# A change to a kernel

A Trainium2 kernel in raw Bass. Each change is traced through the code before it is run; then its result is given, and at the end why.

## The inputs

From the reference program:

~~~python
kernel_name = 'mk_prb_d1_jaxref_r4_c3cc49'
_drawn_inputs = setup_inputs
def setup_inputs(seed: int=0):
    np.random.seed(seed)
    _w = jnp.asarray
    def _L0_attn_setup():
        import jax, jax.numpy as jnp
        import numpy as np
        N_HEAD = 16
        N_EMBED = 512
        N_BLOCK = 512
        THETA = 10000.0
        def _rope_cos_sin(n_head, head_dim):
            freqs = THETA ** (-(jnp.arange(0, head_dim, 2, dtype=jnp.float32) / head_dim))
            t = jnp.arange(n_head, dtype=jnp.float32)
            ang = jnp.outer(t, freqs)
            return (jnp.cos(ang)[None, :, None, :], jnp.sin(ang)[None, :, None, :])
        def _apply_rope(x, cos, sin):
            B, H, T, hd = x.shape
            xp = x.reshape(B, H, T, hd // 2, 2)
            a, b = (xp[..., 0], xp[..., 1])
            out = jnp.stack([a * cos - b * sin, a * sin + b * cos], axis=-1)
            return out.reshape(B, H, T, hd)
        key = jax.random.key(seed)
        ks = jax.random.split(key, 5)
        E = N_EMBED
        x = jax.random.normal(ks[0], (2, 512, E), dtype=jnp.float32)
        s = 1.0 / np.sqrt(E)
        w_attn = jax.random.normal(ks[1], (E, 3 * E), dtype=jnp.float32) * s
        b_attn = jnp.zeros((3 * E,), dtype=jnp.float32)
        w_proj = jax.random.normal(ks[2], (E, E), dtype=jnp.float32) * s
        b_proj = jnp.zeros((E,), dtype=jnp.float32)
        return {'x': x, 'w_attn': w_attn, 'b_attn': b_attn, 'w_proj': w_proj, 'b_proj': b_proj}
    _L0_attn_in = _L0_attn_setup()
    def _L0_ffn_setup():
        import jax, jax.numpy as jnp
        import numpy as np
        TOP_K = 2
        key = jax.random.key(seed)
        k1, k2, k3, k4 = jax.random.split(key, 4)
        B, S, H, I, E = (2, 256, 512, 352, 8)
        hidden_states = jax.random.normal(k1, (B, S, H), dtype=jnp.float32)
        gate_w = jax.random.normal(k2, (E, H), dtype=jnp.float32) * (1.0 / np.sqrt(H))
        w1 = jax.random.normal(k3, (E, 2 * I, H), dtype=jnp.float32) * (1.0 / np.sqrt(H))
        w2 = jax.random.normal(k4, (E, H, I), dtype=jnp.float32) * (1.0 / np.sqrt(I))
        return {'hidden_states': hidden_states, 'gate_w': gate_w, 'w1': w1, 'w2': w2}
    _L0_ffn_in = _L0_ffn_setup()
    _d = {'L0_attn_x': _L0_attn_in['x'], 'L0_attn_w_attn': _L0_attn_in['w_attn'], 'L0_attn_b_attn': _L0_attn_in['b_attn'], 'L0_attn_w_proj': _L0_attn_in['w_proj'], 'L0_attn_b_proj': _L0_attn_in['b_proj'], 'L0_ffn_gate_w': _L0_ffn_in['gate_w'], 'L0_ffn_w1': _L0_ffn_in['w1'], 'L0_ffn_w2': _L0_ffn_in['w2']}
    _x0 = _d['L0_attn_x']
    _d['L0_attn_x'] = jax.random.normal(jax.random.fold_in(jax.random.key(seed), 1), (2, 1024, 512), dtype=_x0.dtype)
    del _x0
    return _d
def setup_inputs(seed=0):
    import zlib
    import numpy as np
    out = dict(_drawn_inputs(seed))
    spreads = {'L0_attn_b_attn': (0.0, 0.8), 'L0_attn_b_proj': (0.0, 0.1)}
    factors = {}
    for name, (base, spread) in spreads.items():
        noise = np.random.default_rng([zlib.crc32(name.encode()), seed]).standard_normal(out[name].shape)
        drawn = base * np.exp(spread * noise) if base else spread * noise
        out[name] = jnp.asarray(drawn.astype(out[name].dtype))
    for name, factor in factors.items():
        out[name] = (out[name] * factor).astype(out[name].dtype)
    return out
~~~

## The kernel

This version passes the check below. Parts that the changes do not touch are left out, as marked.

~~~python
import concourse.bass as bass
from concourse import mybir
from contextlib import ExitStack
F32 = mybir.dt.float32
F32R = mybir.dt.float32r
BF16 = mybir.dt.bfloat16
U32 = mybir.dt.uint32
I32 = mybir.dt.int32
ALU = mybir.AluOpType
ACT = mybir.ActivationFunctionType
AX = mybir.AxisListType
P = 128
B, S, D = 2, 1024, 512
T = B * S
H, HD = 16, 32
DK = D // P
CH = 512
NCH = T // CH
TPC = CH // P
NT = T // P
E, I, TOPK = 8, 352, 2
HG = P // HD
NG = H // HG
QK_TILES = 2 * NG
EPS = 1e-5
# ... lines 26 to 31 stand in the diff
class Memory:
    def __init__(self, nc, ctx):
        self.nc, self.ctx = nc, ctx
    def sbuf(self, name, shape, dtype):
        return self.ctx.enter_context(self.nc.sbuf_tensor(name, shape, dtype))
    def psum(self, name, shape, dtype=F32):
        return self.ctx.enter_context(self.nc.psum_tensor(name, shape, dtype))
    def sem(self, name):
        return self.ctx.enter_context(self.nc.semaphore(name))
def project_qkv(nc, keep, scratch, x, w_attn, bias_qk, bias_qk_pair, bias_v, gate_t, rope_cos, rope_sin,
                rope_cos_col, rope_sin_col):
    ctx = ExitStack()
    with ctx:
        m = Memory(nc, ctx)
        w_raw = m.sbuf("w_raw", [P, DK, 3 * D], F32)
        w_hi = m.sbuf("w_hi", [P, DK, 3 * D], F32R)
# ... lines 48 to 54 stand in the diff
        small = m.sbuf("small", [P, 8, QK_TILES], F32)
        bias_col, bias_pair, cos_col, sin_col, bias_rot, bias_tmp = (small[:, i, :] for i in range(6))
        bias_v_row = m.sbuf("bias_v_row", [P, D], F32)
        stats = m.sbuf("stats", [P, NT, 6], F32)
        mean_var = m.sbuf("mean_var", [P, NT, 2], F32)
        zeros = m.sbuf("zeros", [P, D], F32)
        eps = m.sbuf("eps", [P, 1], F32)
        root = m.sbuf("root", [P, NT], F32)
        newton = m.sbuf("newton", [P, NT], F32)
        rstd = m.sbuf("rstd", [P, NT], F32)
        shift = m.sbuf("shift", [P, TPC], F32)
        xt_hi = m.sbuf("xt_hi", [P, DK, CH], F32R)
        xt_lo = m.sbuf("xt_lo", [P, DK, CH], F32R)
        logits_t = m.sbuf("logits_t", [P, CH], F32)
        STG = 4
        st_hi = m.sbuf("st_hi", [P, STG, CH], F32R)
        st_lo = m.sbuf("st_lo", [P, STG, CH], F32R)
        st_v = m.sbuf("st_v", [P, TPC, D], F32)
        x_raw = keep["x_rows"]
        xn = m.sbuf("xn", [P, TPC, D], F32)
        ident, logits = m.sbuf("ident", [P, P], F32), keep["logits"]
        RING = 6
        banks = [m.psum(f"bank{i}", [P, CH]) for i in range(RING)]
        USES = DK + 1 + TPC + QK_TILES + 1
        U_GATE, U_V, U_QK, U_LT = DK, DK + 1, DK + 1 + TPC, DK + 1 + TPC + QK_TILES
        x_in = [m.sem(f"x_in{c}") for c in range(NCH)]
        w_in = [m.sem(f"w_in{i}") for i in range(3)]
        rope_in = m.sem("rope_in")
        small_in = m.sem("small_in")
        gate_in = m.sem("gate_in")
        chain = m.sem("dve_chain")
        stats_done = m.sem("stats_done")
        zeros_done = m.sem("zeros_done")
        cleared = m.sem("cleared")
        eps_done = m.sem("eps_done")
        root_done = m.sem("root_done")
        rstd_done = m.sem("rstd_done")
        shift_done = m.sem("shift_done")
        xn_done = m.sem("xn_done")
        pool_chain = m.sem("pool_chain")
# ... lines 95 to 100 stand in the diff
        hi_done = m.sem("hi_done")
        bank_free = m.sem("bank_free")
        xn_stored = m.sem("xn_stored")
        st_free = [m.sem(f"st_free{i}") for i in range(STG)]
        v_free = [m.sem(f"v_free{a}") for a in range(TPC)]
        st_ready = m.sem("st_ready")
        v_ready = m.sem("v_ready")
        w_view = w_attn.rearrange("(k p) n -> p k n", p=P)
        x_view = x.rearrange("b (c a p) d -> (b c) p a d", p=P, a=TPC)
# ... lines 110 to 115 stand in the diff
        def _(sp):
            sp.sem_inc(bank_free, 1)
            for s in st_free:
# ... lines 119 to 126 stand in the diff
                for a in range(TPC):
                    sp.wait_ge(v_ready, c * TPC + (a + 1))
                    sp.dma_start(v_view[:, bass.ds(c * TPC + a, 1), :], st_v[:, a:a + 1, :]).then_inc(v_free[a], 16)
                for i in range(QK_TILES):
                    sp.wait_ge(st_ready, c * QK_TILES + (i + 1))
                    sp.dma_start(qk_hi_view[i, :, bass.ds(c * CH, CH)], as_f32(st_hi[:, i % STG, :])).then_inc(st_free[i % STG], 16)
                    sp.dma_start(qk_lo_view[i, :, bass.ds(c * CH, CH)], as_f32(st_lo[:, i % STG, :])).then_inc(st_free[i % STG], 16)
            for s in st_free:
# ... lines 135 to 141 stand in the diff
            nc.gpsimd.memset(ident[:], 0.0).then_inc(pool_chain, 1)
# ... lines 143 to 176 stand in the diff
                pool.wait_ge(xn_stored, c * 16)
                for a in range(TPC):
                    t = c * TPC + a
                    nc.gpsimd.tensor_scalar(xn[:, a, :], x_raw[:, t, :], mean_var[:, t, 0:1], rstd[:, t:t + 1],
# ... lines 181 to 202 stand in the diff
            act.wait_ge(shift_done, 1)
# ... lines 204 to 224 stand in the diff
            def link(ins):
                n[0] += 1
                ins.then_inc(chain, 1)
                dve.wait_ge(chain, n[0])
            def invert(lo, hi, number):
                r, v, t = rstd[:, lo:hi], mean_var[:, lo:hi, 1], newton[:, lo:hi]
                dve.wait_ge(root_done, number)
                link(nc.vector.reciprocal(r, root[:, lo:hi]))
                link(nc.vector.tensor_tensor(t, r, r, ALU.mult))
                link(nc.vector.scalar_tensor_tensor(t, v, EPS, t, ALU.add, ALU.mult))
                link(nc.vector.tensor_scalar(t, t, -0.5, 1.5, ALU.mult, ALU.add))
                nc.vector.tensor_tensor(r, r, t, ALU.mult).then_inc(rstd_done, 1)
                dve.wait_ge(rstd_done, number)
# ... lines 238 to 244 stand in the diff
                link(last)
# ... lines 246 to 289 stand in the diff
                     + [(v_ready, TPC, a + 1) for a in range(TPC)]
                     + [(st_ready, QK_TILES, i + 1) for i in range(QK_TILES)] + [(bank_free, DK + 2, DK + 2)])
            def claim(c, u):
                if u >= RING:
                    sem, per, number = reads[u - RING]
                    pe.wait_ge(sem, c * per + number + (sem is bank_free))
                else:
                    pe.wait_ge(bank_free, c * (DK + 2) + 1)
            def split_product(out, a_hi, a_lo, b_hi, b_lo):
                for k in range(DK):
                    nc.tensor.matmul(out, a_hi(k), b_hi(k), start=(k == 0), stop=False)
                    nc.tensor.matmul(out, a_hi(k), b_lo(k), start=False, stop=False)
# ... lines 302 to 308 stand in the diff
                    claim(c, k)
                    for a in range(TPC):
# ... lines 311 to 320 stand in the diff
                    split_product(banks[u % RING][:], lambda k: xt_hi[:, k, a * P:(a + 1) * P],
                                  lambda k: xt_lo[:, k, a * P:(a + 1) * P], lambda k: w_hi[:, k, 2 * D:3 * D],
                                  lambda k: w_lo[:, k, 2 * D:3 * D]).then_inc(bank_full, 1)
                for i in range(QK_TILES):
                    u = U_QK + i
                    if i % NG == 0:
                        pe.wait_ge(wqk_done, i // NG + 1)
                    claim(c, u)
                    split_product(banks[u % RING][:], lambda k: w_hi[:, k, i * P:(i + 1) * P],
                                  lambda k: w_lo[:, k, i * P:(i + 1) * P], lambda k: xt_hi[:, k, :],
# ... lines 331 to 333 left out
                pe.wait_ge(bank_free, c * (DK + 2) + DK + 2)
                for a in range(TPC):
                    last = nc.tensor.transpose(banks[u % RING][:, a * P:(a + 1) * P], logits_t[:, a * P:(a + 1) * P], ident[:])
                last.then_inc(bank_full, 1)
def route(nc, m, keep, count_banks):
    rank_ps, total_ps = count_banks
    logits = keep["logits"]
    iota_e = m.sbuf("iota_e", [P, E], F32)
    iota_rows = m.sbuf("iota_rows", [P, NT], F32)
    iota_tile = m.sbuf("iota_tile", [1, SLOT_TILES], F32)
    before = m.sbuf("before", [P, P], BF16)
# ... lines 345 to 360 left out
    base = m.sbuf("base", [P, E], F32)
# ... lines 362 to 365 left out
    passed = m.sbuf("passed", [1, SLOT_TILES, E], F32)
    owner = m.sbuf("owner", [1, 2, SLOT_TILES], F32)
    consts, pool_chain = m.sem("consts_r"), m.sem("pool_chain_r")
    chain, shift_done, exp_done = m.sem("chain_r"), m.sem("shift_done_r"), m.sem("exp_done_r")
    both_done, counted = m.sem("both_done"), m.sem("counted")
    route_done = m.sem("route_done")
    def pool_part(pool):
# ... lines 373 to 376 left out
        nc.gpsimd.iota(iota_tile[:], pattern=[[1, SLOT_TILES]], base=0, channel_multiplier=0,
# ... lines 378 to 380 left out
        nc.gpsimd.memset(before[:], 0.0).then_inc(pool_chain, 1)
        pool.wait_ge(pool_chain, 1)
        nc.gpsimd.affine_select(out=before[:], in_=before[:], compare_op=ALU.is_ge, fill=1.0, base=0,
                                pattern=[[-1, P]], channel_multiplier=1).then_inc(consts, 1)
    def act_part(act):
        act.wait_ge(shift_done, 1)
# ... lines 387 to 393 left out
    def dve_part(dve):
# ... lines 395 to 399 left out
        V = nc.vector
        def per_tile(ap):
            return ap.unsqueeze(2).to_broadcast([P, NT, E])
        link(V.tensor_reduce(top1[:], logits[:], AX.X, ALU.max))
        V.tensor_tensor(shifted[:], logits[:], per_tile(top1[:]), ALU.subtract).then_inc(shift_done, 1)
        dve.wait_ge(exp_done, 1)
        link(V.tensor_reduce(denom[:, 0, :], expd[:], AX.X, ALU.add))
        link(V.reciprocal(denom[:, 1, :], denom[:, 0, :]))
        link(V.tensor_tensor(prob[:], expd[:], per_tile(denom[:, 1, :]), ALU.mult))
        for a in range(NT):
            last = V.max(best[:, a, :], prob[:, a, :])
        link(last)
        for a in range(NT):
            last = V.max_index(best_at[:, a, :], best[:, a, :], prob[:, a, :])
        link(last)
        link(V.tensor_copy(chosen[:], best_at[:, :, 0:TOPK]))
        dve.wait_ge(consts, 5)
        for j in range(TOPK):
            last = V.tensor_tensor(mask[:, j], iota_e[:].unsqueeze(1).to_broadcast([P, NT, E]),
                                   per_tile(chosen[:, :, j]), ALU.is_equal)
        link(last)
        V.tensor_tensor(both[:], mask[:, 0], mask[:, 1], ALU.add).then_inc(both_done, 1)
        link(V.tensor_tensor(pair_sum[:, 0, :], best[:, :, 0], best[:, :, 1], ALU.add))
        link(V.reciprocal(pair_sum[:, 1, :], pair_sum[:, 0, :]))
        for j in range(TOPK):
            V.tensor_tensor(keep["weight"][:, j, :], best[:, :, j], pair_sum[:, 1, :], ALU.mult)
# ... lines 426 to 428 left out
        for a in range(NT):
            link(V.tensor_tensor(prefix[:, a + 1, :], prefix[:, a, :], total[:, a, :], ALU.add))
        link(V.tensor_tensor(over[:], prefix[:, NT, :].unsqueeze(2).to_broadcast([P, E, NT]),
# ... lines 432 to 440 left out
        for j in range(TOPK):
            last = V.tensor_tensor(picked[:, j], mask[:, j], place[:], ALU.mult)
# ... lines 443 to 449 left out
        V.tensor_copy(keep["tile_expert"][:], owner[:, 1, :]).then_inc(route_done, 1)
    return pool_part, act_part, pe_part, dve_part, route_done
def experts(nc, keep, scratch, x, w_proj, b_proj, w1_t, w2_t):
    ctx = ExitStack()
    with ctx:
        m = Memory(nc, ctx)
        o_t, tile_expert = keep["o_t"], keep["tile_expert"]
# ... lines 457 to 472 left out
        ident_done, pool_chain = m.sem("ident3_done"), m.sem("pool_chain3")
# ... lines 474 to 480 left out
        turned, turned_read = m.sem("rows_turned"), m.sem("rows_t_done")
# ... lines 482 to 501 left out
        def _(sp):
# ... lines 503 to 512 left out
            def tile(i, r, half):
                if not early(i):
                    sp.wait_ge(turned, i - 1)
                sp.dma_start(rows[:, r:r + 1, :], in_rows[bass.ds(i, 1)].rearrange("a p d -> p a d")).then_inc(rows_in[r], 16)
# ... lines 517 to 520 left out
        def _(pool):
            nc.gpsimd.memset(ident[:], 0.0).then_inc(pool_chain, 1)
            pool.wait_ge(pool_chain, 1)
# ... lines 524 to 526 left out
            for a in range(NT):
                pool.wait_ge(res_in[a % RES], 16 * (a // RES + 1))
                nc.gpsimd.tensor_tensor(res[:, a % RES, :], res[:, a % RES, :], bp[:], ALU.add).then_inc(biased, 1)
# ... lines 530 to 532 left out
            def tile(i, r, half):
                pool.wait_ge(y_read, i + 1)
                pool.dma_start(y_rows[bass.ds(i, 1)].rearrange("a p d -> p a d"), y[:, r:r + 1, :]).then_inc(y_out[r], 16)
            run_tiles(pool, tile)
            pool.wait_ge(y_out[0], 16 * ((SLOT_TILES + 1) // 2))
            pool.wait_ge(y_out[1], 16 * (SLOT_TILES // 2))
        @block.scalar
        def _(act):
            act.dma_start(bp[:], b_proj.partition_broadcast(P)).then_inc(bp_in, 16)
# ... lines 542 to 547 left out
            def rows_to_sbuf(i, r):
                act.wait_ge(turned, i + 1)
                if not early(i):
                    act.wait_ge(gu_full, 2 * (i - 1))
                nc.scalar.copy(rows_t[r][:], turn_ps[:]).then_inc(turned_read, 1)
            def y_to_sbuf(i, r, half):
# ... lines 554 to 556 left out
                nc.scalar.copy(y[:, r, :], down[r][:]).then_inc(y_read, 1)
# ... lines 558 to 571 left out
        def _(dve):
            for a in range(NT):
                dve.wait_ge(proj_full, a + 1)
                dve.wait_ge(biased, a + 1)
                nc.vector.tensor_tensor(res[:, a % RES, :], gu[a % 2][0][:], res[:, a % RES, :], ALU.add).then_inc(res_done, 1)
# ... lines 577 to 582 left out
            def tile(i, r, half):
# ... lines 584 to 589 left out
                nc.vector.tensor_tensor(hidden[r][:], gu[r][1][:, 0:I], gated[:], ALU.mult).then_inc(hidden_done, 1)
# ... lines 591 to 593 left out
        def _(pe):
            pe.wait_ge(wp_in, 16)
            for a in range(NT):
                if a >= 2:
                    pe.wait_ge(res_done, a - 1)
                for g in range(NG):
                    last = nc.tensor.matmul(gu[a % 2][0][:], o_t[:, g, a * P:(a + 1) * P], wp[:, g, :],
                                            start=(g == 0), stop=(g == NG - 1))
                last.then_inc(proj_full, 1)
            pe.wait_ge(ident_done, 1)
            pe.wait_ge(res_done, NT)
            def turn_rows(i, r, half):
# ... lines 606 to 608 left out
                for k in range(DK):
                    last = nc.tensor.transpose(turn_ps[:, k * P:(k + 1) * P], rows[:, r, k * P:(k + 1) * P], ident[:])
                last.then_inc(turned, 1)
            def up(i, r, e, j):
                for k in range(DK):
                    last = nc.tensor.matmul(gu[r][j][:, 0:I], rows_t[r][:, k * P:(k + 1) * P],
                                            w1[:, bass.ds(e, 1), k, j * I:(j + 1) * I].rearrange("p o n -> p (o n)"),
                                            start=(k == 0), stop=(k == DK - 1))
                last.then_inc(gu_full, 1)
            def turn_hidden(i, r):
# ... lines 619 to 621 left out
                for k, (at, n) in enumerate(I_TILES):
                    last = nc.tensor.transpose(hid_ps[0:n, k * P:(k + 1) * P], hidden[r][:, at:at + n], ident[:])
                last.then_inc(hid_turned, 1)
            def down_product(i, r, e):
# ... lines 626 to 628 left out
                for k, (at, n) in enumerate(I_TILES):
                    last = nc.tensor.matmul(down[r][:], hidden_t[r][0:n, k, :],
                                            w2[0:n, bass.ds(e, 1), k, :].rearrange("p o n -> p (o n)"),
                                            start=(k == 0), stop=(k == len(I_TILES) - 1))
                last.then_inc(y_full, 1)
# ... lines 634 to 656 left out
def combine(nc, keep, scratch, out):
    RINGS = 4
    ctx = ExitStack()
    with ctx:
        m = Memory(nc, ctx)
        first = m.sbuf("first", [P, RINGS, D], F32)
# ... lines 663 to 673 left out
        def _(pool):
            for a in range(NT):
# ... lines 676 to 678 left out
                for j, row in enumerate((first, second)):
                    pool.indirect_dma_start(out=row[:, r, :], out_offset=None, in_=scratch["y"],
                                            in_offset=bass.IndirectOffsetOnAxis(ap=slot[:, j, a:a + 1], axis=0)).then_inc(got[j][r], 16)
# ... lines 682 to 695 left out
        def _(dve):
            for a in range(NT):
# ... lines 698 to 700 left out
                nc.vector.scalar_tensor_tensor(total[:, r, :], first[:, r, :], weight[:, 0, a:a + 1], total[:, r, :],
                                               ALU.mult, ALU.add).then_inc(one_added, 1)
                dve.wait_ge(got[1][r], nth)
                dve.wait_ge(one_added, a + 1)
                nc.vector.scalar_tensor_tensor(total[:, r, :], second[:, r, :], weight[:, 1, a:a + 1], total[:, r, :],
                                               ALU.mult, ALU.add).then_inc(both_added, 1)
def attend(nc, keep, scratch):
    PAIR = 2
    PAIRS = HG // PAIR
    SETS = B * PAIRS
# ... lines 711 to 713 left out
    STACK = 3 * HD + 2
# ... lines 715 to 719 left out
    RING = 3
# ... lines 721 to 727 left out
    def bank_before(at, turned):
        back, bank = 0, bank_at(at)
        while True:
# ... lines 731 to 733 left out
            if bank_at(at) == bank and (turned or at != TURN_AT):
                return back, at
    ctx = ExitStack()
    with ctx:
        m = Memory(nc, ctx)
        q_st = [m.sbuf(f"q_stack{i}", [P, PAIR, S], F32R) for i in range(SETS)]
        k_st = [m.sbuf(f"k_stack{i}", [P, PAIR, S], F32R) for i in range(SETS)]
        v_st = [m.sbuf(f"v_ones{i}", [P, TQ, PAIR, 2 * HD], F32) for i in range(SETS)]
# ... lines 742 to 754 left out
        o_t = keep["o_t"]
# ... lines 756 to 759 left out
        blank, consts, minus_ones = m.sem("blank"), m.sem("consts"), m.sem("minus_ones")
        loaded = [m.sem(f"stack_in{i}") for i in range(SETS)]
# ... lines 762 to 764 left out
        mx_done, turned = m.sem("mx_done"), m.sem("mx_turned")
# ... lines 766 to 775 left out
        def stack_rows(name):
            return scratch[name].rearrange("(r h d) t -> r d h t", r=2, d=HD)
        v_rows = scratch["v"].rearrange("(a p) (h d) -> h p a d", p=P, d=HD)
        route_pool, route_act, route_pe, route_dve, route_done = route(nc, m, keep, scores_t[0:2])
        block = ctx.enter_context(nc.Block())
        def run_rounds(engine, round_):
            round_(0, 0, 0)
            with engine.Fori(0, NG - 1) as g:
                for s in range(1, SETS + 1):
                    round_(g * SETS + s, s % SETS, g + s // SETS)
            for s in range(1, SETS):
                round_((NG - 1) * SETS + s, s, NG - 1)
        def below(n, number):
            return n < number if isinstance(n, int) else number > 1
# ... lines 790 to 794 left out
        def norm_at(n, i, g, k, norm):
# ... lines 796 to 798 left out
            elif not (isinstance(n, int) and n == 0):
                c, q = divmod(k + NORM_LATE, PIECES)
                if c < NC:
                    norm(n - 1, (i - 1) % SETS, g - (i == 0), c, q)
        @block.sync
        def _(sp):
            for s, n in ((exp_done, RING), (pv_done, PR), (o_read, NC), (norm_done, NORMS)):
                sp.sem_inc(s, n)
            def load(i, g):
                b, pair = i // PAIRS, i % PAIRS
                toks = slice(b * S, (b + 1) * S)
                for part, r, (hi0, hi1, lo) in ((q_st[i], 0, (0, 2, 1)), (k_st[i], 1, (0, 1, 2))):
                    for at, name in ((hi0, "qk_hi"), (lo, "qk_lo"), (hi1, "qk_hi")):
                        sp.dma_start(as_f32(part[at * HD:(at + 1) * HD, :, :]),
                                     stack_rows(name)[r, :, bass.ds(g * HG + pair * PAIR, PAIR), toks]).then_inc(loaded[i], 16)
                for h in range(PAIR):
                    src = v_rows[bass.ds(g * HG + pair * PAIR + h, 1), :, b * TQ:(b + 1) * TQ, :]
                    sp.dma_start(v_st[i][:, :, h, 0:HD], src.rearrange("o p a d -> (o p) a d")).then_inc(loaded[i], 16)
            def rows(n, i):
                sp.wait_ge(row_lo_done, n + 1)
                for at, row in ((3 * HD, row_hi), (3 * HD + 1, row_lo)):
                    sp.dma_start(as_f32(q_st[i][at:at + 1, :, :].rearrange("o h (i t) -> o (h i) t", t=P)),
                                 as_f32(row[:])).then_inc(row_in, 16)
            def round_(n, i, g):
                if below(n, ROUNDS - 3):
                    if not (isinstance(n, int) and n == 0):
                        sp.wait_ge(pv_done, n * NS + PR)
                    load((i + 3) % SETS, g + (i + 3) // SETS)
                if below(n, ROUNDS - 1):
                    rows(n + 1, (i + 1) % SETS)
            for i in range(3):
                load(i, 0)
            rows(0, 0)
# ... lines 832 to 837 stand in the diff
            for i in range(SETS):
                nc.gpsimd.memset(v_st[i][:, :, :, HD:2 * HD], 1.0).then_inc(consts, 1)
            pool.wait_ge(blank, 4)
            for t in (ident, ident16):
                nc.gpsimd.affine_select(out=t[:], in_=t[:], compare_op=ALU.not_equal, fill=1.0, base=0,
                                        pattern=[[-1, P]], channel_multiplier=1).then_inc(consts, 1)
# ... lines 844 to 848 left out
            for a in range(NT):
                for j in range(TOPK):
                    pool.indirect_dma_start(out=scratch["routed"], out_offset=bass.IndirectOffsetOnAxis(
                        ap=keep["slot"][:, j, a:a + 1], axis=0), in_=keep["x_rows"][:, a, :], in_offset=None).then_inc(scattered, 16)
            def norm(n, i, g, c, q):
                b, cols = i // PAIRS, slice(q * PW, (q + 1) * PW)
                pool.wait_ge(inv_done, norm_number(n, c, q))
                nc.gpsimd.tensor_tensor(o_t[:, bass.ds(g, 1), b * S + c * CH + q * PW:b * S + c * CH + (q + 1) * PW],
                                        o_raw[:, c:c + 1, cols], inv[:, c:c + 1, cols], ALU.mult).then_inc(norm_done, 1)
# ... lines 858 to 861 left out
            for q in range(NORM_LATE, PIECES):
                norm(ROUNDS - 1, SETS - 1, NG - 1, 0, q)
            for q in range(PIECES):
                norm(ROUNDS - 1, SETS - 1, NG - 1, 1, q)
            pool.wait_ge(scattered, 16 * TOPK * NT)
        @block.scalar
        def _(act):
            def row_high(n):
                act.wait_ge(turned, n + 1)
                if not (isinstance(n, int) and n == 0):
                    act.wait_ge(row_in, n * 32)
                nc.scalar.copy(row_hi[:], mb[TURN_BANK][0:PAIR * TQ, 0:P]).then_inc(row_hi_done, 1)
            def o_out(n, i, c, h, row):
                at = (i % PAIRS * PAIR + h) * HD
                to = (o_raw, sums)[row][at:at + HD, c, :]
# ... lines 877 to 880 left out
                ins = nc.scalar.activation(to, o_acc[c][(2 * h + row) * HD:(2 * h + row + 1) * HD, :], ACT.Copy,
# ... lines 882 to 884 left out
            def round_(n, i, g):
                for k, (c, j) in enumerate(steps):
                    w = min(CH, (c + 1) * CH - j * P)
                    for h in range(PAIR):
# ... lines 889 to 893 left out
                        if k in (1, 2) and not (isinstance(n, int) and n == 0):
                            o_out(n - 1, (i - 1) % SETS, 1, k - 1, h)
# ... lines 896 to 902 left out
            for h in range(PAIR):
                for row in range(2):
                    o_out(ROUNDS - 1, SETS - 1, 1, h, row)
        @block.vector
        def _(dve):
# ... lines 908 to 917 left out
            def row_low(n):
                dve.wait_ge(row_hi_done, n + 1)
                nc.vector.tensor_tensor(row_lo[:], mb[TURN_BANK][0:PAIR * TQ, 0:P], as_f32(row_hi[:]), ALU.subtract).then_inc(row_lo_done, 1)
            def invert(n, i, g, c, q):
                cols = slice(q * PW, (q + 1) * PW)
                dve.wait_ge(o_read, n * NC + (c + 1 + NC))
                dve.wait_ge(norm_done, norm_number(n, c, q))
                nc.vector.reciprocal(inv[:, c, cols], sums[:, c, cols]).then_inc(inv_done, 1)
            def round_(n, i, g):
                for k in range(NS):
                    if k == TURN_STEP + 1 and below(n, ROUNDS - 1):
                        row_low(n + 1)
                    if below(n, ROUNDS - 2):
                        for u in range(k * PER, (k + 1) * PER):
                            unit(n + 2, (i + 2) % SETS, u)
                    norm_at(n, i, g, k, invert)
# ... lines 934 to 941 stand in the diff
            for u in range(NU):
                if u == TURN_AT + 2:
                    row_low(0)
                unit(1, 1, u)
            join(1, 1)
            run_rounds(dve, round_)
            for q in range(NORM_LATE, PIECES):
                invert(ROUNDS - 1, SETS - 1, NG - 1, 0, q)
            for q in range(PIECES):
                invert(ROUNDS - 1, SETS - 1, NG - 1, 1, q)
        @block.tensor
        def _(pe):
            def claim(n, at):
                back, before = bank_before(at, not (isinstance(n, int) and n == 0))
                if isinstance(n, int) and n < back:
# ... lines 957 to 959 left out
                else:
                    number = before - (before > TURN_AT) + 1
                    pe.wait_ge(m_free, min(n * NU - back * NU + number, ROUNDS * NU) if isinstance(n, int) else n * NU + (number - back * NU))
            def unit(n, i, u):
# ... lines 964 to 968 left out
                last = nc.tensor.matmul(out[:, 0:w], q_st[i][0:3 * HD, h, t * P:(t + 1) * P],
                                        k_st[i][0:3 * HD, h, c * CH:c * CH + w], start=True, stop=not diag)
                if diag:
                    last = nc.tensor.matmul(out[:, w - P:w], ident16[:], mask_m[:], start=False, stop=True)
                last.then_inc(m_full, 1)
            def turn(n, i, frame):
                pe.wait_ge(mx_done, n + 1)
                claim(frame, TURN_AT)
                nc.tensor.transpose(mb[TURN_BANK][0:PAIR * TQ, 0:P], mx[i % 2][:].rearrange("p h i -> p (h i)"), ident[:]).then_inc(turned, 1)
            def scores(n, i, k, h):
# ... lines 979 to 985 left out
                last = nc.tensor.matmul(out[:, 0:w], k_st[i][0:STACK, h, j * P:(j + 1) * P],
                                        q_st[i][0:STACK, h, t0:t0 + w], start=True, stop=not diag)
                if diag:
                    last = nc.tensor.matmul(out[:, 0:P], ident16[:], mask_t[:], start=False, stop=True)
                last.then_inc(st_full, 1)
            def values(n, i, k):
# ... lines 992 to 996 left out
                for h in range(PAIR):
                    last = nc.tensor.matmul(o_acc[c][2 * HD * h:2 * HD * (h + 1), CH - w:CH], v_st[i][:, j, h, :],
                                            probs[:, k % PR, h, 0:w], start=(j == 0), stop=(j == (c + 1) * TPC - 1))
                last.then_inc(pv_done, 1)
            def round_(n, i, g):
                if below(n, ROUNDS - 2):
                    pe.wait_ge(loaded[(i + 2) % SETS], (g + ((i + 2) // SETS + 1)) * 16 * LOADS)
                for k in range(NS):
                    if k == TURN_STEP and below(n, ROUNDS - 1):
                        turn(n + 1, (i + 1) % SETS, n + 2)
                    for h in range(PAIR):
                        if k + 1 < NS:
                            scores(n, i, k + 1, h)
                        elif below(n, ROUNDS - 1):
                            if h == 0:
                                pe.wait_ge(row_in, n * 32 + 64)
                            scores(n + 1, (i + 1) % SETS, 0, h)
                        if below(n, ROUNDS - 2):
                            unit(n + 2, (i + 2) % SETS, k * PER + h)
                    values(n, i, k)
            route_pe(pe)
            pe.wait_ge(consts, SETS + 4)
            pe.wait_ge(minus_ones, SETS)
# ... lines 1020 to 1030 left out
                scores(0, 0, 0, h)
            nc.disable_value_cache = True
            run_rounds(pe, round_)
            nc.disable_value_cache = False
def attention_and_experts(nc, x, w_attn, bias_qk, bias_qk_pair, bias_v, w_proj, b_proj, gate_t, w1_t, w2_t,
                          rope_cos, rope_sin, rope_cos_col, rope_sin_col, out):
    scratch = {
# ... lines 1038 to 1044 stand in the diff
    ctx = ExitStack()
    with ctx:
        m = Memory(nc, ctx)
        keep = {
            "o_t": m.sbuf("o_t", [P, NG, T], F32),
            "slot": m.sbuf("slot", [P, TOPK, NT], U32),
            "weight": m.sbuf("weight", [P, TOPK, NT], F32),
            "tile_expert": m.sbuf("tile_expert", [1, SLOT_TILES], I32),
        }
        with ExitStack() as until_attended:
            m = Memory(nc, until_attended)
            keep["x_rows"] = m.sbuf("x_rows", [P, NT, D], F32)
            keep["logits"] = m.sbuf("logits", [P, NT, E], F32)
            project_qkv(nc, keep, scratch, x, w_attn, bias_qk, bias_qk_pair, bias_v, gate_t, rope_cos, rope_sin,
                        rope_cos_col, rope_sin_col)
            attend(nc, keep, scratch)
        experts(nc, keep, scratch, x, w_proj, b_proj, w1_t, w2_t)
        combine(nc, keep, scratch, out)
def kernel(L0_attn_x, L0_attn_w_attn, L0_attn_b_attn, L0_attn_w_proj, L0_attn_b_proj, L0_ffn_gate_w, L0_ffn_w1, L0_ffn_w2):
# ... lines 1064 to 1066 left out
    half = HD // 2
    freqs = np.float32(10000.0) ** (-(np.arange(0, HD, 2, dtype=np.float32) / np.float32(HD)))
# ... lines 1069 to 1071 left out
    def columns(v):
        return v.reshape(QK_TILES, P).T
    b = np.asarray(L0_attn_b_attn)
    b_qk = b[:2 * D]
    pair = b_qk.reshape(-1, 2)[:, ::-1].reshape(-1)
    laid_out = {
        "x": L0_attn_x, "w_attn": L0_attn_w_attn, "bias_qk": columns(b_qk), "bias_qk_pair": columns(pair),
        "bias_v": b[2 * D:], "w_proj": L0_attn_w_proj, "b_proj": L0_attn_b_proj,
        "gate_t": np.asarray(L0_ffn_gate_w).T, "w1_t": np.asarray(L0_ffn_w1).transpose(0, 2, 1),
        "w2_t": np.asarray(L0_ffn_w2).transpose(0, 2, 1), "rope_cos": cos, "rope_sin": sin,
# ... lines 1082 to 1085 left out
    for name, value in laid_out.items():
        a = np.ascontiguousarray(value)
        arrays[f"in_{name}"] = a
        args.append(nc.dram_tensor(f"in_{name}", a.shape, mybir.dt.from_np(a.dtype), kind="ExternalInput").ap())
    args.append(nc.dram_tensor("out_0", (B, S, D), F32, kind="ExternalOutput").ap())
# ... lines 1091 to 1093 left out
~~~

## The check

Each version is built for the chip and then run in the instruction-level simulator with its race detector on. The run must end, and the outputs must be finite and agree with the reference within bounds. A version can fail by a data race, a semaphore race, a deadlock, NaN or inf, wrong values, a read of memory that it has not written, or a refusal by the build. The simulator fills memory that was never written with NaN and refuses most reads of bytes that still belong to an earlier tile.

## Change 1, to the kernel above

~~~diff
--- before.py
+++ after.py
@@ -26,6 +26,8 @@
 SCALE = float(D) ** -0.5
 NEG = -3.0e38
 SLOT_TILES = T * TOPK // P + E - 1
+CLEARS = 5
+CLEAR_TILES = -(-SLOT_TILES // (NCH * CLEARS)) * NCH * CLEARS
 I_TILES = [(0, 128), (128, 128), (256, 96)]
 def as_f32(ap):
     return ap.bitcast(F32)
@@ -48,7 +50,7 @@
         w_lo = m.sbuf("w_lo", [P, DK, 3 * D], F32R)
         cos_row = m.sbuf("cos_row", [P, D], F32)
         sin_row = m.sbuf("sin_row", [P, D], F32)
-        turned = m.sbuf("turned", [P, DK, D], F32)
+        turned = [keep["o_t"][:, i, :].rearrange("p (k n) -> p k n", n=D) for i in range(2)]
         gate_raw = m.sbuf("gate_raw", [P, DK, E], F32)
         gate_hi = m.sbuf("gate_hi", [P, DK, E], F32R)
         gate_lo = m.sbuf("gate_lo", [P, DK, E], F32R)
@@ -95,6 +97,9 @@
         ident_done = m.sem("ident_done")
         whi_done = m.sem("whi_done")
         wlo_done = m.sem("wlo_done")
+        turn_done = m.sem("turn_done")
+        sum_done = m.sem("sum_done")
+        wqk_hi_done = m.sem("wqk_hi_done")
         wqk_done = m.sem("wqk_done")
         bias_done = m.sem("bias_done")
         bank_full = m.sem("bank_full")
@@ -110,6 +115,7 @@
         qk_hi_view = scratch["qk_hi"].rearrange("(m p) t -> m p t", p=P)
         qk_lo_view = scratch["qk_lo"].rearrange("(m p) t -> m p t", p=P)
         v_view = scratch["v"].rearrange("(a p) d -> p a d", p=P)
+        clear_rows = scratch["routed"].rearrange("(n j p) d -> n p j d", n=NCH * CLEARS, p=P)
         parts = [(2 * D, 3 * D), (0, D), (D, 2 * D)]
         block = ctx.enter_context(nc.Block())
         @block.sync
@@ -119,8 +125,18 @@
                 sp.sem_inc(s, 32)
             for s in v_free:
                 sp.sem_inc(s, 16)
-            for c in range(NCH):
+            def load_x(c):
                 sp.dma_start(x_raw[:, c * TPC:(c + 1) * TPC, :], x_view[c]).then_inc(x_in[c], 16)
+            def load_w(i):
+                lo, hi = parts[i]
+                sp.dma_start(w_raw[:, :, lo:hi], w_view[:, :, lo:hi]).then_inc(w_in[i], 16)
+            load_x(0)
+            load_w(1)
+            load_w(0)
+            load_x(1)
+            load_w(2)
+            for c in range(2, NCH):
+                load_x(c)
             with sp.Fori(0, NCH) as c:
                 sp.wait_ge(xn_done, (c + 1) * TPC)
                 sp.dma_start(x_raw[:, bass.ds(c * TPC, TPC), :], xn[:]).then_inc(xn_stored, 16)
@@ -135,7 +151,7 @@
                 sp.wait_ge(s, 32 + 32 * NCH * QK_TILES // STG)
             for s in v_free:
                 sp.wait_ge(s, 16 + 16 * NCH)
-            sp.wait_ge(cleared, 16)
+            sp.wait_ge(cleared, 16 * NCH * CLEARS)
             sp.wait_ge(xn_stored, 16 * NCH)
         @block.gpsimd
         def _(pool):
@@ -143,34 +159,21 @@
             pool.wait_ge(pool_chain, 1)
             nc.gpsimd.affine_select(out=ident[:], in_=ident[:], compare_op=ALU.not_equal, fill=1.0, base=0,
                                     pattern=[[-1, P]], channel_multiplier=1).then_inc(ident_done, 1)
-            done = 1
             pool.wait_ge(rope_in, 32)
             sign = sin_row[:].rearrange("p (n two) -> p n two", two=2)
-            t = turned[:].rearrange("p k (n two) -> p k n two", two=2)
             for i, (lo, hi) in enumerate(parts[1:]):
                 w = w_raw[:, :, lo:hi]
                 pair = w.rearrange("p k (n two) -> p k n two", two=2)
+                t = turned[i].rearrange("p k (n two) -> p k n two", two=2)
                 pool.wait_ge(w_in[1 + i], 16)
-                if i:
-                    pool.wait_ge(wqk_done, i)
                 for k in range(DK):
                     for j in range(2):
                         last = nc.gpsimd.tensor_tensor(t[:, k, :, j], pair[:, k, :, 1 - j], sign[:, :, j], ALU.mult)
                 last.then_inc(pool_chain, 1)
-                done += 1
-                pool.wait_ge(pool_chain, done)
+                pool.wait_ge(pool_chain, 2 + i)
                 for k in range(DK):
                     last = nc.gpsimd.tensor_tensor(w[:, k, :], w[:, k, :], cos_row[:], ALU.mult)
-                last.then_inc(pool_chain, 1)
-                done += 1
-                pool.wait_ge(pool_chain, done)
-                nc.gpsimd.tensor_tensor(w, w, turned[:], ALU.add).then_inc(pool_chain, 1)
-                done += 1
-                pool.wait_ge(pool_chain, done)
-                nc.gpsimd.tensor_copy(w_hi[:, :, lo:hi], w).then_inc(pool_chain, 1)
-                done += 1
-                pool.wait_ge(pool_chain, done)
-                nc.gpsimd.tensor_tensor(w_lo[:, :, lo:hi], w, as_f32(w_hi[:, :, lo:hi]), ALU.subtract).then_inc(wqk_done, 1)
+                last.then_inc(turn_done, 1)
             for c in range(1, NCH):
                 pool.wait_ge(rstd_done, 2)
                 pool.wait_ge(bank_full, (c - 1) * USES + DK)
@@ -181,22 +184,14 @@
                                             ALU.subtract, ALU.mult).then_inc(xn_done, 1)
         @block.scalar
         def _(act):
+            act.dma_start(cos_row[:], rope_cos.partition_broadcast(P)).then_inc(rope_in, 16)
+            act.dma_start(sin_row[:], rope_sin.partition_broadcast(P)).then_inc(rope_in, 16)
+            act.dma_start(gate_raw[:], gate_t.rearrange("(k p) e -> p k e", p=P)).then_inc(gate_in, 16)
+            act.dma_start(bias_v_row[:], bias_v.partition_broadcast(P)).then_inc(small_in, 16)
             act.dma_start(small[:, 0, :], bias_qk).then_inc(small_in, 16)
             act.dma_start(small[:, 1, :], bias_qk_pair).then_inc(small_in, 16)
             act.dma_start(small[:, 2, :], rope_cos_col).then_inc(small_in, 16)
             act.dma_start(small[:, 3, :], rope_sin_col).then_inc(small_in, 16)
-            act.dma_start(bias_v_row[:], bias_v.partition_broadcast(P)).then_inc(small_in, 16)
-            act.dma_start(gate_raw[:], gate_t.rearrange("(k p) e -> p k e", p=P)).then_inc(gate_in, 16)
-            act.dma_start(cos_row[:], rope_cos.partition_broadcast(P)).then_inc(rope_in, 16)
-            act.dma_start(sin_row[:], rope_sin.partition_broadcast(P)).then_inc(rope_in, 16)
-            for i in (1, 0, 2):
-                lo, hi = parts[i]
-                act.dma_start(w_raw[:, :, lo:hi], w_view[:, :, lo:hi]).then_inc(w_in[i], 16)
-            act.wait_ge(zeros_done, 1)
-            act.dma_start(scratch["routed"].rearrange("(i p) d -> p i d", p=P),
-                          zeros[:].unsqueeze(1).to_broadcast([P, SLOT_TILES, D])).then_inc(cleared, 16)
-            act.wait_ge(gate_in, 16)
-            nc.scalar.copy(gate_hi[:], gate_raw[:]).then_inc(whi_done, 1)
             act.wait_ge(stats_done, 1)
             act.wait_ge(eps_done, 1)
             nc.scalar.activation(root[:, 0:TPC], mean_var[:, 0:TPC, 1], ACT.Sqrt, bias=eps[:]).then_inc(root_done, 1)
@@ -204,21 +199,38 @@
             for a in range(TPC):
                 nc.scalar.activation(xn[:, a, :], x_raw[:, a, :], ACT.Identity, bias=shift[:, a:a + 1],
                                      scale=rstd[:, a:a + 1]).then_inc(xn_done, 1)
-            act.wait_ge(stats_done, NCH)
-            nc.scalar.activation(root[:, TPC:NT], mean_var[:, TPC:NT, 1], ACT.Sqrt, bias=eps[:]).then_inc(root_done, 1)
-            act.wait_ge(w_in[0], 16)
-            nc.scalar.copy(w_hi[:, :, 2 * D:3 * D], w_raw[:, :, 2 * D:3 * D]).then_inc(whi_done, 1)
-            act.wait_ge(bias_done, 1)
-            with act.Fori(0, NCH) as c:
+            act.wait_ge(gate_in, 16)
+            nc.scalar.copy(gate_hi[:], gate_raw[:]).then_inc(whi_done, 1)
+            act.wait_ge(zeros_done, 1)
+            def qk_high(i):
+                lo, hi = parts[1 + i]
+                act.wait_ge(sum_done, i + 1)
+                nc.scalar.copy(w_hi[:, :, lo:hi], w_raw[:, :, lo:hi]).then_inc(wqk_hi_done, 1)
+            def chunk(c):
+                first = isinstance(c, int)
                 for k in range(DK):
                     act.wait_ge(bank_full, c * USES + (k + 1))
                     nc.scalar.copy(xt_hi[:, k, :], banks[k % RING][:]).then_inc(hi_done, 1)
+                if first:
+                    act.wait_ge(w_in[0], 16)
+                    nc.scalar.copy(w_hi[:, :, 2 * D:3 * D], w_raw[:, :, 2 * D:3 * D]).then_inc(whi_done, 1)
+                    qk_high(0)
                 for i in range(QK_TILES):
                     u = U_QK + i
                     act.wait_ge(bank_full, c * USES + (u + 1))
-                    act.wait_ge(st_free[i % STG], (c * (QK_TILES // STG) + (i // STG + 1)) * 32)
+                    act.wait_ge(st_free[i % STG], c * (QK_TILES // STG * 32) + (i // STG + 1) * 32)
                     nc.scalar.activation(st_hi[:, i % STG, :], banks[u % RING][:], ACT.Identity,
                                          bias=bias_rot[:, i:i + 1]).then_inc(hi_done, 1)
+                    if i < CLEARS:
+                        act.dma_start(clear_rows[bass.ds(c * CLEARS + i, 1)].rearrange("o p j d -> (o p) j d"),
+                                      zeros[:].unsqueeze(1).to_broadcast([P, CLEAR_TILES // (NCH * CLEARS), D])).then_inc(cleared, 16)
+                    if first and i == 0:
+                        act.wait_ge(stats_done, NCH)
+                        nc.scalar.activation(root[:, TPC:NT], mean_var[:, TPC:NT, 1], ACT.Sqrt, bias=eps[:]).then_inc(root_done, 1)
+                        qk_high(1)
+            chunk(0)
+            with act.Fori(1, NCH) as c:
+                chunk(c)
         @block.vector
         def _(dve):
             n = [0]
@@ -238,7 +250,7 @@
             nc.vector.memset(zeros[:], 0.0).then_inc(zeros_done, 1)
             link(nc.vector.memset(logits_t[:], 0.0))
             nc.vector.memset(eps[:], EPS).then_inc(eps_done, 1)
-            for c in range(NCH):
+            def statistics(c):
                 dve.wait_ge(x_in[c], 16)
                 for a in range(TPC):
                     last = nc.vector.bn_stats(stats[:, c * TPC + a, :], x_raw[:, c * TPC + a, :])
@@ -246,44 +258,68 @@
                 for a in range(TPC):
                     last = nc.vector.bn_aggr(mean_var[:, c * TPC + a, :], stats[:, c * TPC + a, :])
                 last.then_inc(stats_done, 1)
-                if c == 0:
-                    invert(0, TPC, 1)
-                    nc.vector.scalar_tensor_tensor(shift[:], mean_var[:, 0:TPC, 0], -1.0, rstd[:, 0:TPC],
-                                                   ALU.mult, ALU.mult).then_inc(shift_done, 1)
-            invert(TPC, NT, 2)
+            def qk_sum(i):
+                w = w_raw[:, :, parts[1 + i][0]:parts[1 + i][1]]
+                dve.wait_ge(turn_done, i + 1)
+                nc.vector.tensor_tensor(w, w, turned[i], ALU.add).then_inc(sum_done, 1)
+            def qk_low(i):
+                lo, hi = parts[1 + i]
+                dve.wait_ge(wqk_hi_done, i + 1)
+                nc.vector.tensor_tensor(w_lo[:, :, lo:hi], w_raw[:, :, lo:hi], as_f32(w_hi[:, :, lo:hi]), ALU.subtract).then_inc(wqk_done, 1)
+            statistics(0)
+            invert(0, TPC, 1)
+            nc.vector.scalar_tensor_tensor(shift[:], mean_var[:, 0:TPC, 0], -1.0, rstd[:, 0:TPC],
+                                           ALU.mult, ALU.mult).then_inc(shift_done, 1)
             dve.wait_ge(whi_done, 1)
             nc.vector.tensor_tensor(gate_lo[:], gate_raw[:], as_f32(gate_hi[:]), ALU.subtract).then_inc(wlo_done, 1)
-            dve.wait_ge(whi_done, 2)
-            nc.vector.tensor_tensor(w_lo[:, :, 2 * D:3 * D], w_raw[:, :, 2 * D:3 * D], as_f32(w_hi[:, :, 2 * D:3 * D]),
-                                    ALU.subtract).then_inc(wlo_done, 1)
             dve.wait_ge(small_in, 80)
             link(nc.vector.tensor_tensor(bias_tmp, bias_pair, sin_col, ALU.mult))
             link(nc.vector.tensor_tensor(bias_rot, bias_col, cos_col, ALU.mult))
             nc.vector.tensor_tensor(bias_rot, bias_rot, bias_tmp, ALU.add).then_inc(bias_done, 1)
             dve.wait_ge(bias_done, 1)
-            with dve.Fori(0, NCH) as c:
+            def chunk(c):
+                first = isinstance(c, int)
                 HI = DK + QK_TILES
                 for k in range(DK):
                     dve.wait_ge(hi_done, c * HI + (k + 1))
                     nc.vector.tensor_tensor(xt_lo[:, k, :], banks[k % RING][:], as_f32(xt_hi[:, k, :]),
                                             ALU.subtract).then_inc(bank_free, 1)
+                if first:
+                    dve.wait_ge(whi_done, 2)
+                    nc.vector.tensor_tensor(w_lo[:, :, 2 * D:3 * D], w_raw[:, :, 2 * D:3 * D], as_f32(w_hi[:, :, 2 * D:3 * D]),
+                                            ALU.subtract).then_inc(wlo_done, 1)
                 u = U_GATE
                 dve.wait_ge(bank_full, c * USES + (u + 1))
                 nc.vector.tensor_copy(logits_t[0:E, :], banks[u % RING][0:E, :]).then_inc(bank_free, 1)
+                if first:
+                    qk_sum(0)
                 for a in range(TPC):
                     u = U_V + a
                     dve.wait_ge(bank_full, c * USES + (u + 1))
-                    dve.wait_ge(v_free[a], (c + 1) * 16)
+                    dve.wait_ge(v_free[a], c * 16 + 16)
                     nc.vector.tensor_tensor(st_v[:, a, :], banks[u % RING][:], bias_v_row[:], ALU.add).then_inc(v_ready, 1)
+                    if first and a == 1:
+                        qk_low(0)
+                    if first and a >= 1:
+                        statistics(a)
+                if first:
+                    qk_sum(1)
                 for i in range(QK_TILES):
                     u = U_QK + i
                     dve.wait_ge(hi_done, c * HI + (DK + i + 1))
                     nc.vector.scalar_tensor_tensor(st_lo[:, i % STG, :], banks[u % RING][:], bias_rot[:, i:i + 1],
                                                    as_f32(st_hi[:, i % STG, :]), ALU.add, ALU.subtract).then_inc(st_ready, 1)
+                    if first and i == 0:
+                        invert(TPC, NT, 2)
+                    if first and i == 1:
+                        qk_low(1)
                 u = U_LT
                 dve.wait_ge(bank_full, c * USES + (u + 1))
                 nc.vector.tensor_copy(logits[:, bass.ds(c * TPC, TPC), :],
                                       banks[u % RING][:].rearrange("p (a q) -> p a q", q=P)[:, :, 0:E]).then_inc(bank_free, 1)
+            chunk(0)
+            with dve.Fori(1, NCH) as c:
+                chunk(c)
         @block.tensor
         def _(pe):
             reads = ([(bank_free, DK + 2, k + 1) for k in range(DK)] + [(bank_free, DK + 2, DK + 1)]
@@ -302,7 +338,6 @@
                     last = nc.tensor.matmul(out, a_lo(k), b_hi(k), start=False, stop=(k == DK - 1))
                 return last
             pe.wait_ge(ident_done, 1)
-            pe.wait_ge(wlo_done, 2)
             with pe.Fori(0, NCH) as c:
                 pe.wait_ge(xn_done, (c + 1) * TPC)
                 for k in range(DK):
@@ -311,10 +346,12 @@
                         last = nc.tensor.transpose(banks[k % RING][:, a * P:(a + 1) * P], xn[:, a, k * P:(k + 1) * P], ident[:])
                     last.then_inc(bank_full, 1)
                 pe.wait_ge(bank_free, c * (DK + 2) + DK + 1)
+                pe.wait_ge(wlo_done, 1)
                 u = U_GATE
                 claim(c, u)
                 split_product(banks[u % RING][0:E, :], lambda k: gate_hi[:, k, :], lambda k: gate_lo[:, k, :],
                               lambda k: xt_hi[:, k, :], lambda k: xt_lo[:, k, :]).then_inc(bank_full, 1)
+                pe.wait_ge(wlo_done, 2)
                 for a in range(TPC):
                     u = U_V + a
                     claim(c, u)
@@ -832,6 +869,9 @@
             run_rounds(sp, round_)
         @block.gpsimd
         def _(pool):
+            for i in range(SETS):
+                nc.gpsimd.memset(as_f32(k_st[i][3 * HD:STACK, :, :]), -1.0).then_inc(minus_ones, 1)
+            pool.wait_ge(minus_ones, SETS)
             route_pool(pool)
             for t in (ident, ident16, mask_m, mask_t):
                 nc.gpsimd.memset(t[:], 0.0).then_inc(blank, 1)
@@ -934,8 +974,6 @@
                 if below(n, ROUNDS - 2):
                     join(n + 2, (i + 2) % SETS)
             route_dve(dve)
-            for i in range(SETS):
-                nc.vector.memset(as_f32(k_st[i][3 * HD:STACK, :, :]), -1.0).then_inc(minus_ones, 1)
             for u in range(NU):
                 unit(0, 0, u)
             join(0, 0)
@@ -1038,7 +1076,7 @@
         "qk_hi": nc.dram_tensor("qk_hi", [2 * D, T], F32).ap(),
         "qk_lo": nc.dram_tensor("qk_lo", [2 * D, T], F32).ap(),
         "v": nc.dram_tensor("v_all", [T, D], F32).ap(),
-        "routed": nc.dram_tensor("routed", [SLOT_TILES * P, D], F32).ap(),
+        "routed": nc.dram_tensor("routed", [CLEAR_TILES * P, D], F32).ap(),
         "y": nc.dram_tensor("y_all", [SLOT_TILES * P, D], F32).ap(),
         "res": nc.dram_tensor("res_all", [T, D], F32).ap(),
     }
~~~

### Trace

1. Hunks, in order.
- Constants: `CLEARS = 5`, `CLEAR_TILES`.
- `turned`: its own SBUF buffer becomes two views of `keep["o_t"]`.
- Semaphores `turn_done`, `sum_done`, `wqk_hi_done` are added.
- `clear_rows` view of `scratch["routed"]` is added.
- SP: weight loads move here, interleaved with the x loads; the final `cleared` count changes.
- Pool: only the turn and the cosine product remain, with waits on `pool_chain` 2 and 3.
- ACT: DMAs reordered; `bias_done` wait dropped; chunk 0 peeled, holding the `w_hi` copies, the second root and the clears.
- DVE: statistics, q/k sums, q/k low parts and the second `invert` move into a peeled chunk 0.
- PE: the wait for `wlo_done` 2 is split into 1 and 2 inside the loop.
- attend: the -1 memset of `k_st` rows 96:98 moves from DVE to Pool.
- `routed` grows to `CLEAR_TILES * P` rows.

2. Clear sizes. `SLOT_TILES` = 2048*2/128 + 8 - 1 = 39. `CLEAR_TILES` = ceil(39/20)*20 = 40, so `routed` has 5120 rows. `"(n j p) d -> n p j d"` with n = 20 and p = 128 gives j = 2, and the source is broadcast to [128, 40/20 = 2, 512]. The shapes agree. The index `c * CLEARS + i` runs 0..4 for c = 0, 5..9 for c = 1 and 15..19 for c = 3, inside 20 blocks, all disjoint. Twenty DMAs add 320, and SP waits for `16 * NCH * CLEARS` = 320, a full total, so no partial count is relied upon. `zeros` is covered by `act.wait_ge(zeros_done, 1)` ahead of the first clear. The scatter into `routed` happens in the next block, after SP's wait. The readers index slot tiles 0..38, so tile 39 is only extra.

3. `turned` views. `o_t[:, i, :]` is [128, 2048], and n = 512 gives k = 4 = DK, the old shape. Views 0 and 1 are disjoint. Is `o_t` in use here? In the printed code it is first written by attend's `norm`, in a later block. SBUF use falls by the old 8 KiB.

4. Pool counts. The ident memset makes `pool_chain` 1; the turn of i = 0 makes it 2, that of i = 1 makes it 3; the waits are `2 + i`. The in-place `w * cos_row` overwrites what the turn read through `1 - j`, so the wait is needed, and it is there. Each Q7 core runs its share in order, so the last turn's completion covers the earlier ones. The removed `wqk_done` wait is not needed for reuse of `turned`; there are two now. `turn_done` becomes 1 and 2.

5. The q/k weight chain. DVE `qk_sum(i)` waits `turn_done` i+1, and Pool had already waited for the turn, so both `w` and `turned[i]` are complete. `sum_done` releases ACT's `qk_high`; `wqk_hi_done` releases `qk_low`, which reads DVE's own sum through the round trip DVE → ACT → DVE, so the same-engine read has a semaphore, one of the cures that the Trainium skill's Vector engine page names. `wqk_done` 1 and 2 match PE's `i // NG + 1` at i = 0 and i = 4. The column ranges come from `parts[1]` and `parts[2]`, and the loads signal `w_in[1]`, `w_in[2]`. V is `w_in[0]`, waited by ACT before its copy and carried to DVE by `whi_done` 2.

6. The dropped `bias_done` wait. ACT reads `bias_rot[:, i:i + 1]` in the QK loop: who orders that read after DVE's write? DVE executes `dve.wait_ge(bias_done, 1)` before `chunk(0)`, and only then `qk_sum(0)` with `sum_done` 1. ACT's `qk_high(0)` waits `sum_done` 1 before its QK loop. The order is therefore transitive, and `act.wait_ge(sum_done, i + 1)` closes it.

7. Start-up, chunk 0. ACT needs stats 1 and eps, makes `root_done` 1, awaits `shift_done`, writes four xn, then copies `gate_hi` (`whi_done` 1). DVE runs `statistics(0)`, `invert(…, 1)`, shift, then waits `whi_done` 1, in that dependency order. PE starts at `xn_done` 4 and `bank_free` 1 (SP's own increment), and transposes k = 0..3 to reach `bank_full` 4. ACT copies each, `hi_done` 4; DVE subtracts, `bank_free` 5. PE's `bank_free` 5 then passes, and `wlo_done` 1 was given before DVE's chunk.

8. Middle of chunk 0. ACT after `hi_done` 4: V copy, `whi_done` 2, then waits `sum_done` 1. DVE: `w_lo` for V, `wlo_done` 2; gate copy at `bank_full` 5, `bank_free` 6; `qk_sum(0)`. No cycle: PE's gate product needs only `wlo_done` 1. PE's V tiles u = 5..8 need `wlo_done` 2 and claims `bank_free` 1, 2, 3, 4, all past. DVE takes a = 0, a = 1, then `qk_low(0)` (ACT is already released), `statistics(1)`; a = 2 and a = 3 give `statistics(2)` and `statistics(3)`. The chunks are 1..3, total `stats_done` 4 = NCH. SP issued every `load_x` before its loop, so the `x_in` waits end. Then `qk_sum(1)`.

9. QK in chunk 0. PE u = 9 needs `wqk_done` 1 and `bank_free` 5: given. ACT i = 0 gives `hi_done` 5, issues a clear, waits `stats_done` 4 (DVE is past it), roots, `root_done` 2, and waits `sum_done` 2 (DVE has issued it ahead of its QK loop). DVE i = 0 needs `hi_done` 5, then `invert(TPC, NT, 2)` needs `root_done` 2. DVE i = 1 needs `hi_done` 6, which ACT gives after `qk_high(1)`; then `qk_low(1)`, `wqk_done` 2, for PE at i = 4. Claims: u = 10 needs `bank_free` 6; u = 11..14 need `v_ready` 1..4; u = 15..17 need `st_ready` 1..3. No cycle closes.

10. Later chunks. Pool's c = 1 needs `rstd_done` 2, given in chunk 0, plus `bank_full` 4 and `xn_stored` 16. PE then sees `xn_done` 8. In `Fori(1, NCH)`, c = 1 gives `hi_done` base 12, `bank_full` base 18; st_free is `c * 64 + (i // 4 + 1) * 32`, at c = 1, i = 4: 128, against 32 initial plus 96 from three earlier uses. The last, c = 3, i = 7, asks 256 = 32 + 7*32. v_free `c * 16 + 16` equals the old form. No `link` falls inside the dynamic loop, so the static `n[0]` stays right.

11. x rows. SP stores xn into `x_raw` chunk 0 at `xn_done` 4 while DVE may be in `statistics(1)`. Does this collide? The statistics read other tile indices; chunk 0 was read before `shift_done`. Chunk c ≥ 1 is stored after Pool's xn, which follows `rstd_done` 2 and so all statistics.

12. PE's moved `wlo_done` waits. The transposes read only xn and ident. `logits_t` was zeroed under a `link`, and its later transposes await `bank_free` 6. `w_hi`/`w_lo` writes for K columns overlap PE reads of Q or V columns only in time, never in bytes.

13. attend. SETS = 2*2 = 4. Pool memsets rows 96:98, increments `minus_ones` to 4; PE waits `minus_ones` SETS. The SP loads reach only rows 0:96 of `k_st`. Pool may write SBUF, the value and the fp32 view are the old ones, and its own wait depends on nothing else. The earlier block's DMAs are all waited for before this block.

14. The riskiest new access is ACT's read of `bias_rot` without `bias_done`; `act.wait_ge(sum_done, i + 1)` closes it. The peeled chunk was the likeliest place for a deadlock, and steps 7 to 9 find an order. What remains is the unseen builder behaviour of a dynamic clear DMA on ACT, whose form matches the SP ones. The forecast is a pass.

Verdict before the run: it passes the check (chance of passing: 90 in 100).

### Result

The version passed the check.

## Why change 1 passed

A near version was refused by the build:

~~~text
AssertionError: ran out of SBUF while allocating tensor xn (dt.float32[128, 4, 512]); need 8192B, have 3648B (base=225696, top=229344)
  line 1129, in kernel: attention_and_experts(nc, *args)
  line 1096, in attention_and_experts: project_qkv(nc, keep, scratch, x, w_attn, bias_qk, bias_qk_pair, bias_v, gate_t, rope_cos, rope_sin,
  line 76, in project_qkv: xn = m.sbuf("xn", [P, TPC, D], F32)
  line 38, in sbuf: return self.ctx.enter_context(self.nc.sbuf_tensor(name, shape, dtype))
~~~

From that version to this one:

~~~diff
--- before.py
+++ after.py
@@ -51,5 +51,5 @@
         cos_row = m.sbuf("cos_row", [P, D], F32)
         sin_row = m.sbuf("sin_row", [P, D], F32)
-        turned = [m.sbuf(f"turned{i}", [P, DK, D], F32) for i in range(2)]
+        turned = [keep["o_t"][:, i, :].rearrange("p (k n) -> p k n", n=D) for i in range(2)]
         gate_raw = m.sbuf("gate_raw", [P, DK, E], F32)
         gate_hi = m.sbuf("gate_hi", [P, DK, E], F32R)
@@ -165,5 +165,5 @@
                 w = w_raw[:, :, lo:hi]
                 pair = w.rearrange("p k (n two) -> p k n two", two=2)
-                t = turned[i][:].rearrange("p k (n two) -> p k n two", two=2)
+                t = turned[i].rearrange("p k (n two) -> p k n two", two=2)
                 pool.wait_ge(w_in[1 + i], 16)
                 for k in range(DK):
@@ -262,5 +262,5 @@
                 w = w_raw[:, :, parts[1 + i][0]:parts[1 + i][1]]
                 dve.wait_ge(turn_done, i + 1)
-                nc.vector.tensor_tensor(w, w, turned[i][:], ALU.add).then_inc(sum_done, 1)
+                nc.vector.tensor_tensor(w, w, turned[i], ALU.add).then_inc(sum_done, 1)
             def qk_low(i):
                 lo, hi = parts[1 + i]
~~~

The easiest break was space. Double-buffering the rotated weights takes two [128, 4, 512] fp32 tensors, 8192 B per partition each. The near version allocated both, and the build stopped at `xn`: 8192 B needed, 3648 B left, short by 4544 B. That limit comes from the message.

The line that keeps it right is `turned = [keep["o_t"][:, i, :].rearrange("p (k n) -> p k n", n=D) for i in range(2)]`. It allocates nothing. The 16384 B return, so 20032 B stand before `xn` and 11840 B after it, enough for `ident` at 512 B.

The views are safe by the code. `o_t` is [P, NG, T], so rows 0 and 1 are disjoint runs of 2048 elements. Pool's turn writes them; `dve.wait_ge(turn_done, i + 1)` orders the sum that reads them. The next printed writer is attend's `norm`, in a later block, ordered after Pool's and DVE's own work here.

Peeling chunk 0 moves work among engines, but every hand-over that it adds or moves has a producer that runs first, among them `sum_done`, `wqk_hi_done`, `wqk_done`, and `root_done` 2 before `invert(TPC, NT, 2)`.

On a chip. No chip run of this version is shown, and a pass in the simulator leaves that open.

The trace in hindsight. The forecast was right. Step 3 decided the point that the near version failed: it found the views disjoint, `o_t` idle in this block, and the old buffer's 8 KiB released. Steps 7 to 9 closed the deadlock risk; their semaphore values recount correctly (claims 1 to 4 for the V tiles, 5 and 6 next). 

Step 14 named the `bias_rot` read as the riskiest access, which `sum_done` does order; the near run shows space was the tighter matter. Its remaining doubt, the clear DMA in ACT's dynamic loop, rested on unseen builder behaviour, and the pass settles that for the build and simulator. Step 3's claim about first use of `o_t` rests on printed lines only.

To carry over. When a change double-buffers scratch by viewing a tensor kept for a later phase, check that the views are disjoint, that every read is ordered after the write it needs, that the tensor is idle until then, and that separate buffers would not fit.
